# Layer 0 opening quad: order of the GpSimd sums and residual seeds, and the matching semaphore-count helpers

A Trainium2 kernel in raw Bass, reviewed for correctness before it was run.

## The reference

~~~python
import numpy as np
import jax
import jax.numpy as jnp
def _softmax(x, axis=-1):
    return jax.nn.softmax(x, axis=axis)
def _gelu(x):
    return jax.nn.gelu(x, approximate=True)
def _silu(x):
    return jax.nn.silu(x)
def _sigmoid(x):
    return jax.nn.sigmoid(x)
def _layernorm(x, axis=-1, eps=1e-05):
    m = jnp.mean(x, axis=axis, keepdims=True)
    v = jnp.var(x, axis=axis, keepdims=True)
    return (x - m) / jnp.sqrt(v + eps)
def _scatter_add(tgt, idx, src, axis=0):
    return tgt.at[idx].add(src)
def _segment_sum(src, seg, n):
    return jax.ops.segment_sum(src, seg, n)
kernel_name = 'mk_adaln_ffn_d2_seqx_r2_715063'
def setup_inputs(seed: int=0):
    np.random.seed(seed)
    _w = jnp.asarray
    def _rec_inputs():
        import jax
        import jax.numpy as jnp
        _rk = jax.random.key(seed)
        x = -0.000125 + 0.9999 * jax.random.normal(jax.random.fold_in(_rk, 1), (32, 128, 2048), jnp.float32)
        _lenS = 128 - jax.random.randint(jax.random.fold_in(_rk, 7), (32,), 0, max(1, 128 // 4) + 1, jnp.int32)
        _lenS2 = 128 - jax.random.randint(jax.random.fold_in(_rk, 8), (32,), 0, max(1, 128 // 4) + 1, jnp.int32)
        cond_128 = 0.0061147 + 1.02565 * jax.random.normal(jax.random.fold_in(_rk, 11), (32, 128), jnp.float32)
        fside_S_0 = -0.022604 + 0.987366 * jax.random.normal(jax.random.fold_in(_rk, 12), (128,), jnp.float32)
        return (x, cond_128, fside_S_0)
    x, cond_128, fside_S_0 = _rec_inputs()
    def _L0_cond_setup():
        import jax, jax.numpy as jnp
        import numpy as np
        K = 8
        T = 1.0
        D_EMBD = 128
        IN_C = 128
        OUT_C = 128
        BS = 32
        H = 2048
        HID = 128
        key = jax.random.key(seed)
        ks = jax.random.split(key, 10)
        s = lambda fan_in: 1.0 / np.sqrt(fan_in)
        return {'x': jax.random.normal(ks[0], (BS, IN_C, H), dtype=jnp.float32), 'embedding': jax.random.normal(ks[1], (BS, D_EMBD), dtype=jnp.float32), 'W0': jax.random.normal(ks[2], (D_EMBD, HID), dtype=jnp.float32) * s(D_EMBD), 'b0': jnp.zeros((HID,), dtype=jnp.float32), 'W1': jax.random.normal(ks[3], (HID, HID), dtype=jnp.float32) * s(HID), 'b1': jnp.zeros((HID,), dtype=jnp.float32), 'W2': jax.random.normal(ks[4], (HID, K), dtype=jnp.float32) * s(HID), 'b2': jnp.zeros((K,), dtype=jnp.float32), 'weight': jax.random.normal(ks[5], (K, OUT_C, IN_C, 1), dtype=jnp.float32) * s(IN_C), 'bias_k': jax.random.normal(ks[6], (K, OUT_C), dtype=jnp.float32) * 0.1}
    _L0_cond_all = _L0_cond_setup()
    _L0_cond_in = {k: v for k, v in _L0_cond_all.items() if k in ('W0', 'b0', 'W1', 'b1', 'W2', 'b2', 'weight', 'bias_k')}
    del _L0_cond_all
    def _L0_ffn_setup():
        import jax, jax.numpy as jnp
        import numpy as np
        key = jax.random.key(seed)
        k = jax.random.split(key, 6)
        x = jax.random.normal(k[0], (4, 1024, 2048), jnp.float32)
        W = jax.random.normal(k[1], (2048, 2048), jnp.float32) * 0.02
        bias = jax.random.normal(k[2], (2048,), jnp.float32) * 0.02
        A = jax.random.normal(k[3], (16, 16, 2048), jnp.float32) * 0.02
        Bf = jax.random.normal(k[4], (16, 2048, 16), jnp.float32) * 0.02
        coeffs = jax.random.uniform(k[5], (16,), jnp.float32)
        scales = jnp.full((16,), 0.5, jnp.float32)
        return {'x': x, 'W': W, 'bias': bias, 'A': A, 'Bf': Bf, 'coeffs': coeffs, 'scales': scales}
    _L0_ffn_all = _L0_ffn_setup()
    _L0_ffn_in = {k: v for k, v in _L0_ffn_all.items() if k in ('W', 'bias', 'A', 'Bf', 'coeffs', 'scales')}
    del _L0_ffn_all
    def _L1_cond_setup():
        import jax, jax.numpy as jnp
        import numpy as np
        from jax import lax
        N, C_IN, L = (32, 128, 2048)
        C_OUT, K, GROUPS = (128, 9, 4)
        C_DIM, PAD, STRIDE = (128, 4, 1)
        key = jax.random.key(seed)
        k1, k2, k3, k4, k5 = jax.random.split(key, 5)
        x = jax.random.normal(k1, (N, C_IN, L), dtype=jnp.float32)
        c = jax.random.normal(k2, (N, C_DIM), dtype=jnp.float32)
        weight = jax.random.normal(k3, (C_OUT, C_IN // GROUPS, K), dtype=jnp.float32)
        c_weight = jax.random.normal(k4, (C_OUT, C_DIM), dtype=jnp.float32)
        bias = jax.random.normal(k5, (C_OUT,), dtype=jnp.float32)
        return {'x': x, 'c': c, 'weight': weight, 'c_weight': c_weight, 'bias': bias}
    _L1_cond_all = _L1_cond_setup()
    _L1_cond_in = {k: v for k, v in _L1_cond_all.items() if k in ('weight', 'c_weight')}
    del _L1_cond_all
    def _L1_ffn_setup():
        import jax, jax.numpy as jnp
        import numpy as np
        B, L, H, Dh, M = (4, 1024, 16, 128, 512)
        D = H * Dh
        key = jax.random.key(seed)
        kx, ku, kd, kp = jax.random.split(key, 4)
        x = jax.random.normal(kx, (B, L, D), dtype=jnp.float32)
        up = jax.random.normal(ku, (H, Dh, M), dtype=jnp.float32)
        down = jax.random.normal(kd, (H, M, Dh), dtype=jnp.float32)
        perm = jax.random.permutation(kp, D)
        return {'x': x, 'up': up, 'down': down, 'perm': perm}
    _L1_ffn_all = _L1_ffn_setup()
    _L1_ffn_in = {k: v for k, v in _L1_ffn_all.items() if k in ('up', 'down', 'perm')}
    del _L1_ffn_all
    return {'x': x, 'cond_128': cond_128, 'fside_S_0': fside_S_0, 'L0_cond_W0': _L0_cond_in['W0'], 'L0_cond_b0': _L0_cond_in['b0'], 'L0_cond_W1': _L0_cond_in['W1'], 'L0_cond_b1': _L0_cond_in['b1'], 'L0_cond_W2': _L0_cond_in['W2'], 'L0_cond_b2': _L0_cond_in['b2'], 'L0_cond_weight': _L0_cond_in['weight'], 'L0_cond_bias_k': _L0_cond_in['bias_k'], 'L0_ffn_W': _L0_ffn_in['W'], 'L0_ffn_bias': _L0_ffn_in['bias'], 'L0_ffn_A': _L0_ffn_in['A'], 'L0_ffn_Bf': _L0_ffn_in['Bf'], 'L0_ffn_coeffs': _L0_ffn_in['coeffs'], 'L0_ffn_scales': _L0_ffn_in['scales'], 'L1_cond_weight': _L1_cond_in['weight'], 'L1_cond_c_weight': _L1_cond_in['c_weight'], 'L1_ffn_up': _L1_ffn_in['up'], 'L1_ffn_down': _L1_ffn_in['down'], 'L1_ffn_perm': _L1_ffn_in['perm']}
def reference(x, cond_128, fside_S_0, L0_cond_W0, L0_cond_b0, L0_cond_W1, L0_cond_b1, L0_cond_W2, L0_cond_b2, L0_cond_weight, L0_cond_bias_k, L0_ffn_W, L0_ffn_bias, L0_ffn_A, L0_ffn_Bf, L0_ffn_coeffs, L0_ffn_scales, L1_cond_weight, L1_cond_c_weight, L1_ffn_up, L1_ffn_down, L1_ffn_perm):
    import jax
    import jax.numpy as jnp
    def _L0_cond_ref(x, embedding, W0, b0, W1, b1, W2, b2, weight, bias_k):
        import jax, jax.numpy as jnp
        import numpy as np
        K = 8
        T = 1.0
        D_EMBD = 128
        IN_C = 128
        OUT_C = 128
        BS = 32
        H = 2048
        HID = 128
        h = jax.nn.gelu(embedding @ W0 + b0, approximate=False)
        h = jax.nn.gelu(h @ W1 + b1, approximate=False)
        att = jax.nn.softmax((h @ W2 + b2) / T, axis=-1)
        agg_w = jnp.einsum('bk,koi->boi', att, weight[..., 0])
        agg_b = att @ bias_k
        out = jnp.einsum('boi,bih->boh', agg_w, x) + agg_b[:, :, None]
        return out
    def _L0_ffn_ref(x, W, bias, A, Bf, coeffs, scales):
        import jax, jax.numpy as jnp
        import numpy as np
        out = jnp.einsum('bsd,od->bso', x, W) + bias
        xa = jnp.einsum('bsd,erd->ebsr', x, A)
        w = coeffs * scales
        upd = jnp.einsum('ebsr,eor,e->bso', xa, Bf, w)
        return out + upd
    def _L1_cond_ref(x, c, weight, c_weight, bias):
        import jax, jax.numpy as jnp
        import numpy as np
        from jax import lax
        N, C_IN, L = (32, 128, 2048)
        C_OUT, K, GROUPS = (128, 9, 4)
        C_DIM, PAD, STRIDE = (128, 4, 1)
        out = lax.conv_general_dilated(x, weight, window_strides=(STRIDE,), padding=[(PAD, PAD)], dimension_numbers=('NCH', 'OIH', 'NCH'), feature_group_count=GROUPS)
        ctx = jnp.einsum('nd,od->no', c, c_weight)
        out = out + ctx[:, :, None] + bias[None, :, None]
        return out
    def _L1_ffn_ref(x, up, down, perm):
        import jax, jax.numpy as jnp
        import numpy as np
        B, L, H, Dh, M = (4, 1024, 16, 128, 512)
        D = H * Dh
        b, l, Dm = x.shape
        h, d = (up.shape[0], up.shape[1])
        unperm = jnp.argsort(perm)
        t = x.reshape(b * l, Dm)
        t = t[:, perm]
        t = t.reshape(b * l, h, d)
        t = jnp.einsum('bhd,hdm->bhm', t, up)
        t = jax.nn.gelu(t, approximate=False)
        t = jnp.einsum('bhm,hmd->bhd', t, down)
        t = t.reshape(b * l, h * d)
        t = t[:, unperm]
        out = t.reshape(b, l, Dm)
        return out
    x = x + _L0_ffn_ref(_L0_cond_ref(x, cond_128, L0_cond_W0, L0_cond_b0, L0_cond_W1, L0_cond_b1, L0_cond_W2, L0_cond_b2, L0_cond_weight, L0_cond_bias_k), L0_ffn_W, L0_ffn_bias, L0_ffn_A, L0_ffn_Bf, L0_ffn_coeffs, L0_ffn_scales)
    x = x + _L1_ffn_ref(_L1_cond_ref(x, cond_128, L1_cond_weight, L1_cond_c_weight, fside_S_0), L1_ffn_up, L1_ffn_down, L1_ffn_perm)
    return x
_drawn_inputs = setup_inputs
def setup_inputs(seed=0):
    import zlib
    import numpy as np
    out = dict(_drawn_inputs(seed))
    spreads = {'L0_cond_b0': (0.0, 0.657),
     'L0_cond_b1': (0.0, 0.412),
     'L0_cond_b2': (0.0, 0.372),
     'L0_ffn_scales': (0.5, 0.6)}
    factors = {'L0_ffn_bias': 3.416, 'L0_ffn_coeffs': 5.354}
    for name, (base, spread) in spreads.items():
        noise = np.random.default_rng([zlib.crc32(name.encode()), seed]).standard_normal(out[name].shape)
        drawn = base * np.exp(spread * noise) if base else spread * noise
        out[name] = jnp.asarray(drawn.astype(out[name].dtype))
    for name, factor in factors.items():
        out[name] = (out[name] * factor).astype(out[name].dtype)
    return out
~~~

## The kernel before

This version passed the check below.

Parts that the change does not touch are left out, as marked.

~~~python
import concourse.bass as bass
from concourse import mybir
from contextlib import ExitStack
F32 = mybir.dt.float32
F32R = mybir.dt.float32r
I32 = mybir.dt.int32
ALU = mybir.AluOpType
ACT = mybir.ActivationFunctionType
AX = mybir.AxisListType
P = 128
NB, C, L = 32, 128, 2048
DC = L // P
HALF = L // 2
K = 8
ER = 256
KC = ER // P
G, GC, TAPS, S = 4, 32, 9, 4
Q = L // S
H, M = 16, 512
MC = M // P
RB = 512
BLOCKS = NB * C // RB
SB = RB // C
LEAD = 20
def wait(eng, sem, value):
    if isinstance(value, int) and value <= 0:
        return
    eng.wait_ge(sem, value)
def fp32(ap):
    return ap.bitcast(F32)
QUADS = 32
EARLY = 24
ITEMS = 14
RING = 6
LAST = QUADS * ITEMS
HALVES = ((0, 0), (1, 1), (0, 1), (1, 0))
TILES = 32
R11, R12, R21, R22 = range(4)
T_B11, T_B21, T_T2, T_T1, T_T3, T_T4, T_B22 = range(7)
def weight_chunk(up, down, n):
    return (up, down)[n % 2][:, n // 2, :]
class Shared:
    def __init__(self, nc, ctx):
        def sb(name, shape, dt=F32):
            return ctx.enter_context(nc.sbuf_tensor(name, shape, dt))
        def sem(name):
            return ctx.enter_context(nc.semaphore(name))
        self.kern = sb("kern", [P, L])
        self.u_s = sb("u_s", [P, L + 4])
        self.x1_s = sb("x1_s", [P, 2, HALF])
        self.cbias = sb("cbias", [P, G, NB])
        self.w_hi = [sb(f"w_hi{k}", [P, 4, 512], F32R) for k in range(7)]
        self.w_lo = [sb(f"w_lo{k}", [P, 4, 512], F32R) for k in range(7)]
        self.r_out = [[sem(f"r_out{p}{blk}") for blk in range(4)] for p in range(2)]
        self.cw_in, self.pad_ready = sem("cw_in"), sem("pad_ready")
        self.w_in = [sem(f"w_in{j}") for j in range(4)]
        self.wsplit_hi, self.wsplit_lo = sem("wsplit_hi"), sem("wsplit_lo")
        self.xp_in = [sem(f"xp_in{j}") for j in range(4)]
        self.xp = [self.u_s[:, j * (Q + 2):(j + 1) * (Q + 2)] for j in range(3)]
        self.t_s = [self.u_s[:, 2 * (Q + 2) + j * RB:2 * (Q + 2) + (j + 1) * RB] for j in range(2)]
    def load_group(self, eng, x1_d, xp, j, b, g):
        for s in range(S):
            eng.dma_start(xp[s * GC:(s + 1) * GC, 1:Q + 1],
                          x1_d[b, g * GC:(g + 1) * GC, s, :]).then_inc(self.xp_in[j], 16)
def chunk_of(tile):
    group, w = divmod(tile, 4)
    return 8 * (group % 2) + group // 2 + 4 * (w // 2), w % 2
def resident(tile):
    return tile % 8 in (0, 2)
def room(tile):
    return (tuple(range(10)) + tuple(range(10)) + (2, 3, 4, 5, 0, 8, 1, 9, 2, 3, 4, 5))[tile]
def moves(place, before=TILES):
    return sum(2 - resident(t) for t in range(before) if room(t) == place)
def sweep(q):
    return q // 8
def first_sweeps(q):
    return 0 <= q < QUADS // 2
def batch(q, j):
    return 4 * (q % 8) + j
def turn(q, j):
    order = (0, 2, 1, 3) if q == 0 else (1, 3, 0, 2)
    return 4 * q + order.index(j)
def sums_made(q, n, p):
    if q == 0 and n < 4:
        return 3 * p + n
    return 8 * q + 2 * (1, 3, 2, 4).index(n) + p + 1
def residuals(q, p, blk):
    if q == 0:
        return 2 * (R11, R12, R22, R21).index(blk) + p + 1
    return 8 * q + ((R11, 0), (R11, 1), (R22, 0), (R22, 1), (R21, 0), (R21, 1), (R12, 0), (R12, 1)).index((blk, p)) + 1
def layer0_block(nc, sh, x, cond_w, bias_k, cond_t, w0, b0, w1, b1, w2, b2, w_t, bias, lora_a, lora_b, coeffs, scales,
                 conv_w, ctx_w, fside, ident, up, down, aggb_d, aggw_d, weff_d, t_d, u_d, x1_d):
    with ExitStack() as ctx:
        def sb(name, shape, dt=F32, into=ctx):
            return into.enter_context(nc.sbuf_tensor(name, shape, dt))
        def sem(name):
            return ctx.enter_context(nc.semaphore(name))
        kern = sh.kern
        tw_hi, tw_lo = sh.w_hi, sh.w_lo
        x_n2 = sb("x_n2", [P, 2, HALF])
        raw_n1, raw_n2 = sb("raw_n1", [P, 2, HALF]), sb("raw_n2", [P, 2, HALF])
        agg, bc = sb("agg", [P, 4, P]), sb("bc", [P, 4, P])
        w2_s, b0_s, b1_s, b2_s = sb("w2_s", [P, K]), sb("b0_s", [P, 1]), sb("b1_s", [P, 1]), sb("b2_s", [NB, K])
        logits, expo = sb("logits", [NB, K]), sb("expo", [NB, K])
        peak, total, inverse = sb("peak", [NB, 1]), sb("total", [NB, 1]), sb("inverse", [NB, 1])
        co_s, sc_s, cs = sb("co_s", [P, KC]), sb("sc_s", [P, KC]), sb("cs", [P, KC])
        bk_s, aggb_s = sb("bk_s", [K, P]), sb("aggb_s", [NB, P])
        opening = ExitStack()
        b_hi, b_lo = sb("b_hi", [P, KC, L], F32R, opening), sb("b_lo", [P, KC, L], F32R, opening)
        a_hi = [sb(f"a_hi{j}", [P, KC, P], F32R, opening) for j in range(2)]
        a_lo = [sb(f"a_lo{j}", [P, KC, P], F32R, opening) for j in range(2)]
        a_s = [sb(f"a_s{j}", [P, KC, P], F32, opening) for j in range(2)]
        att16, id_s, mask, bd = (sb("att16", [NB, 16, K], F32, opening), sb("id0_s", [NB, NB], F32, opening),
                                 sb("mask", [P, 4], F32, opening), sb("bd", [P, NB, 4], F32, opening))
        cond_s, w0_s, w1_s = sb("cond_s", [P, NB], F32, opening), sb("w0_s", [P, P], F32, opening), sb("w1_s", [P, P], F32, opening)
        h0, h1 = sb("h0", [P, NB], F32, opening), sb("h1", [P, NB], F32, opening)
        opening.close()
        ring_hi = [sb(f"ring_hi{j}", [P, 4, P], F32R) for j in range(4)]
        ring_lo = [sb(f"ring_lo{j}", [P, 4, P], F32R) for j in range(2)]
        ring_hi += [sb(f"ring_hi{j}", [P, 4, P], F32R) for j in range(4, RING)]
        ring_lo += [sb(f"ring_lo{j}", [P, 4, P], F32R) for j in range(2, RING)]
        r_early = sb("r_early", [P, 4, 512])
        s1 = sb("s1", [P, 2, 512])
        mix = sb("mix", [P, 4, 256])
        ps_v = ctx.enter_context(nc.psum_tensor("ps_v", [P, 2, HALF], F32))
        ps_c = ctx.enter_context(nc.psum_tensor("ps_c0", [P, 4, 512], F32))
        experts = kern[:, HALF:L]
        aggw_stage = [agg[:].rearrange("p j o -> p (j o)"), bc[:].rearrange("p j o -> p (j o)"), kern[:, HALF:HALF + 512], kern[:, HALF + 512:L]]
        bias_s = kern[:, HALF:L]
        tmp = [kern[:, j * 512:(j + 1) * 512] for j in range(2)]
        b_s = [sh.u_s[:, 0:L], raw_n1[:].rearrange("p a n -> p (a n)")]
        wt = [sh.x1_s[:, 0, :], sh.x1_s[:, 1, :], x_n2[:, 0, :], x_n2[:, 1, :], raw_n2[:, 0, :], raw_n2[:, 1, :],
              sh.u_s[:, 0:HALF], sh.u_s[:, HALF:L], raw_n1[:, 0, :], raw_n1[:, 1, :]]
        acc = [ps_c[:, 2 * j:2 * j + 2, :].rearrange("p a n -> p (a n)") for j in range(2)]
        ps_h0, ps_h1 = ps_v[:, 0, 0:NB], ps_v[:, 0, P:P + NB]
        ps_lg, ps_b, ps_att = ps_v[0:NB, 1, 0:K], ps_v[0:NB, 0, 0:P], ps_v[:, 1, P:P + NB]
        ps_w = [ps_v[:, n // 2, n % 2 * 512:(n % 2 + 1) * 512] for n in range(4)]
        x_s = [sh.u_s[:, 0:HALF], x_n2[:, 0, :], sh.u_s[:, HALF:L], x_n2[:, 1, :]]
        raw = [raw_n1[:, 0, :], raw_n2[:, 0, :], raw_n1[:, 1, :], raw_n2[:, 1, :]]
        late = sh.x1_s[:].rearrange("p a (b n) -> p (a b) n", n=512)
        r_s = [[r_early[:, p, :], late[:, p, :], late[:, 2 + p, :], r_early[:, 2 + p, :]] for p in range(2)]
        ps_u, ps_y = [ps_c[:, p, :] for p in range(2)], [ps_c[:, 2 + p, :] for p in range(2)]
        ring_raw = [[raw[2 * p][:, 0:512], raw[2 * p][:, 512:1024], raw[2 * p][:, 0:512], s1[:, p, :],
                     raw[2 * p + 1][:, 0:512], raw[2 * p + 1][:, 512:1024], raw[2 * p][:, 512:1024]] for p in range(2)]
        first_s2 = [mix[:, 2 * p:2 * p + 2, :].rearrange("p a n -> p (a n)") for p in range(2)]
        w_stage = [x_n2[:, j // 2, j % 2 * 512:(j % 2 + 1) * 512] for j in range(4)]
        CW = G * 3 * P
        ctx_w_s, ctx_c_s, fs_s = kern[:, CW:CW + C], kern[:, CW + C:CW + C + NB], kern[:, CW + C + NB:CW + C + NB + G]
        scale_in, cond_in, mlp_in, const_in = (sem(n) for n in ("scale_in", "cond_in", "mlp_in", "const_in"))
        b_in = [sem(f"b_in{n}") for n in range(2 * KC)]
        a_in = [sem(f"a_in{j}") for j in range(2)]
        wt_moved = [sem(f"wt_moved{j}") for j in range(10)]
        mlp_mm, mlp_act, sm_step = sem("mlp_mm"), sem("mlp_act"), sem("sm_step")
        aggw_mm, aggw_ready, aggw_out, aggb_out = sem("aggw_mm"), sem("aggw_ready"), sem("aggw_out"), sem("aggb_out")
        bhi_ready, blo_ready = sem("bhi_ready"), sem("blo_ready")
        ahi_ready, alo_ready, tile_mm, tile_sum = sem("ahi_ready"), sem("alo_ready"), sem("tile_mm"), sem("tile_sum")
        t_ready, twhi_ready, twlo_ready = sem("t_ready"), sem("twhi_ready"), sem("twlo_ready")
        x_or_u_in, agg_in, u_out = ([sem(f"{n}{j}") for j in range(4)] for n in ("x_or_u_in", "agg_in", "u_out"))
        bias_in, r_set, u_mm, u_ready = sem("bias_in"), sem("r_set"), sem("u_mm"), sem("u_ready")
        s_ready, hi_ready, lo_ready, item_mm = sem("s_ready"), sem("hi_ready"), sem("lo_ready"), sem("item_mm")
        u_read, y_read = [sem(f"u_read{p}") for p in range(2)], [sem(f"y_read{p}") for p in range(2)]
        r_in = [[sem(f"r_in{p}{blk}") for blk in range(4)] for p in range(2)]
        tw_in = [sem(f"tw_in{j}") for j in range(2)]
        mix_in, mix_out = sem("mix_in"), sem("mix_out")
        ctx_in, cw_zero, ctx_mm = sem("ctx_in"), sem("cw_zero"), sem("ctx_mm")
        block = ctx.enter_context(nc.Block())
        a_v = lora_a.rearrange("(c p) d -> p c d", p=P)
        pieces = [(c, slice(half * HALF, (half + 1) * HALF)) for half in range(2) for c in range(KC)]
        def room_free(eng, place, before=TILES):
            users = [t for t in range(before) if room(t) == place]
            if place >= 6 and not users:
                eng.wait_ge(blo_ready, 2 * KC)
            elif users and resident(users[-1]):
                eng.wait_ge(twlo_ready, 7 * (users[-1] // 8 + 1))
            elif users:
                eng.wait_ge(wt_moved[place], 16 * moves(place, before))
        def freed_chunks(q, t):
            n = 2 * (ITEMS * (q - QUADS + 1) + t - 2)
            return range(n, n + 2) if 0 <= n < EARLY else ()
        def factor(q, k, p):
            return first_s2[p] if q == 0 and k == 2 else ring_raw[p][k]
        def half_cols(q):
            at = HALVES[sweep(q)][0] * HALF
            return slice(at, at + HALF)
        def x1_block(q, p, blk):
            n, sub = blk // 2, blk % 2
            return x1_d[batch(q, 2 * p + n), :, 2 * HALVES[sweep(q)][0] + sub, :]
        def mixes(q):
            return ((q % 8 - 1, 0), (q % 8 - 1, 1)) if 1 <= q % 8 <= 4 and q < 24 else ()
        def mix_count(q):
            return 8 * sweep(q) + 2 * (q % 8 - 1)
        def quads(slot, first=0):
            for q in range(-1, QUADS):
                for t in range(ITEMS):
                    if ITEMS * q + t >= first:
                        slot(q, t)
        @block.sync
        def _(sp):
            def load_a(c):
                dc, _ = chunk_of(2 * c)
                wait(sp, ahi_ready, c - 1)
                wait(sp, alo_ready, c - 1)
                sp.dma_start(a_s[c % 2][:], a_v[:, :, dc * P:(dc + 1) * P]).then_inc(a_in[c % 2], 16)
            def load_tile(t):
                dc, oh = chunk_of(t)
                room_free(sp, room(t), t)
                sp.dma_start(wt[room(t)], w_t[dc * P:(dc + 1) * P, oh * HALF:(oh + 1) * HALF]).then_inc(wt_moved[room(t)], 16)
            def load_x(q, j):
                b = batch(q, j)
                wait(sp, u_mm, turn(q - 1, j) + 1 if q else 0)
                if q:
                    sp.wait_ge(r_set, residuals(q - 1, j // 2, (R12, R21)[j % 2]))
                sp.dma_start(x_s[j], x[b, :, half_cols(q)]).then_inc(x_or_u_in[j], 16)
            def load_agg(q, j):
# ... lines 215 to 247 left out
            def load_raw(q, j):
# ... lines 249 to 253 left out
                sp.dma_start(raw[j], u_d[HALVES[sweep(q)][1], b, :, :]).then_inc(x_or_u_in[j], 16)
            def load_r(q, p, blk):
                sp.wait_ge(sh.r_out[p][blk], 16 * q)
                sp.dma_start(r_s[p][blk], x1_block(q, p, blk)).then_inc(r_in[p][blk], 16)
            def load_mix(q, i, c):
                oh, dh = HALVES[sweep(q) + 1]
# ... lines 260 to 270 left out
            def slot(q, t):
# ... lines 272 to 275 left out
                if not made:
                    if t in (0, 1):
                        load_r(q, t, R12)
                    if t in (2, 3):
                        load_r(q, t - 2, R21)
                if following:
                    if t in (2, 3):
# ... lines 283 to 285 left out
                elif q + 1 < QUADS:
                    if 7 <= t < 11:
                        load_raw(q + 1, (1, 3, 0, 2)[t - 7])
                    if t in (5, 6):
                        load_r(q + 1, t - 5, R11)
                    if t in (12, 13):
                        load_r(q + 1, t - 12, R22)
                if t == 13 and first_sweeps(q + 2):
                    for j in (1, 3, 0, 2):
# ... lines 295 to 297 left out
                if q == 25 and t in (4, 5):
                    if t == 4:
                        for p in range(2):
                            for blk in range(4):
                                sp.wait_ge(sh.r_out[p][blk], 16 * 25)
                        sp.wait_ge(sh.pad_ready, 3)
                    sh.load_group(sp, x1_d, sh.xp[t - 4], t - 4, 0, t - 4)
# ... lines 305 to 307 left out
            for p in range(2):
                sp.wait_ge(sh.r_out[p][R11], 16 * QUADS)
                sp.wait_ge(sh.r_out[p][R22], 16 * QUADS)
        @block.tensor
        def _(pe):
# ... lines 313 to 417 left out
        def _(act):
# ... lines 419 to 484 left out
            def split(g):
# ... lines 486 to 491 left out
                nc.scalar.activation(ring_hi[g % RING][:].rearrange("p a n -> p (a n)"), factor(q, k, p),
                                     ACT.Copy).then_inc(hi_ready, 1)
            def store_r(q, p, blk):
                if q < 0:
                    return
                if blk in (R11, R12):
                    act.wait_ge(y_read[p], 3 * q + (1 if blk == R11 else 3))
                else:
                    act.wait_ge(u_read[p], 4 * q + (3 if blk == R22 else 4))
                act.dma_start(x1_block(q, p, blk), r_s[p][blk]).then_inc(sh.r_out[p][blk], 16)
            def store_u(q, j):
                act.wait_ge(u_ready, turn(q, j) + 1)
# ... lines 504 to 524 left out
            def slot(q, t):
                if t in (4, 5):
                    store_r(q, t - 4, R11)
                if t in (10, 11):
                    store_r(q, t - 10, R22)
                if t in (12, 13):
                    store_r(q, t - 12, R21)
                if t in (0, 1):
                    store_r(q - 1, t, R12)
                if q == 0 and t == 0:
                    store_u(0, 1)
# ... lines 536 to 556 left out
            for p in range(2):
                store_r(QUADS - 1, p, R12)
        @block.gpsimd
        def _(pool):
# ... lines 561 to 568 left out
                b1, b2 = wt[room(8 * i)], wt[room(8 * i + 2)]
                b11, b12, b21, b22 = b1[:, 0:512], b1[:, 512:1024], b2[:, 0:512], b2[:, 512:1024]
                pool.wait_ge(tile_sum, 8 * i + 3)
                wait(pool, twlo_ready, 7 * i)
                nc.gpsimd.tensor_tensor(tmp[0], b22, b12, ALU.subtract).then_inc(t_ready, 1)
                pool.wait_ge(t_ready, 4 * i + 1)
                nc.gpsimd.tensor_tensor(b12, b12, b11, ALU.subtract).then_inc(t_ready, 1)
                pool.wait_ge(t_ready, 4 * i + 2)
                nc.gpsimd.tensor_tensor(tmp[1], b22, b12, ALU.subtract).then_inc(t_ready, 1)
                pool.wait_ge(t_ready, 4 * i + 3)
                pool.wait_ge(twlo_ready, 7 * i + 1)
                nc.gpsimd.tensor_tensor(b11, b21, tmp[1], ALU.subtract).then_inc(t_ready, 1)
            for i in range(4):
                make_t(i)
            def u_has_come(q, j):
                if first_sweeps(q):
                    pool.wait_ge(u_ready, turn(q, j) + 1)
                else:
                    pool.wait_ge(x_or_u_in[j], 16 * (q + 1))
            def u_is_stored(q, j):
                if first_sweeps(q):
                    pool.wait_ge(u_out[j], 16 * (q + 1))
            def sum1(q, p):
                a21, a22 = raw[2 * p + 1][:, 0:512], raw[2 * p + 1][:, 512:1024]
                u_has_come(q, 2 * p + 1)
                wait(pool, lo_ready, ITEMS * (q - 1) + 7 + p)
                if q == 0:
                    pool.wait_ge(tile_mm, TILES)
                nc.gpsimd.tensor_tensor(s1[:, p, :], a21, a22, ALU.add).then_inc(s_ready, 1)
            def sum3(q, p):
                a11, a21 = raw[2 * p][:, 0:512], raw[2 * p + 1][:, 0:512]
                u_has_come(q, 2 * p)
                u_is_stored(q, 2 * p + 1)
                pool.wait_ge(s_ready, sums_made(q, 1, p))
                nc.gpsimd.tensor_tensor(a21, a11, a21, ALU.subtract).then_inc(s_ready, 1)
            def sum2(q, p):
                a11 = raw[2 * p][:, 0:512]
                if q == 0:
                    u_has_come(q, 2 * p)
                    pool.wait_ge(s_ready, sums_made(q, 1, p))
                else:
                    u_is_stored(q, 2 * p)
                    pool.wait_ge(s_ready, sums_made(q, 3, p))
                    pool.wait_ge(lo_ready, ITEMS * q + p + 1)
                nc.gpsimd.tensor_tensor(factor(q, 2, p), s1[:, p, :], a11, ALU.subtract).then_inc(s_ready, 1)
            def sum4(q, p):
                a12, s2 = raw[2 * p][:, 512:1024], factor(q, 2, p)
                if q == 0:
                    u_is_stored(q, 2 * p)
                pool.wait_ge(s_ready, sums_made(q, 2, p))
                pool.wait_ge(lo_ready, ITEMS * q + 2 + p + 1)
                nc.gpsimd.tensor_tensor(a12, a12, s2, ALU.subtract).then_inc(s_ready, 1)
            def residual(q, p, blk):
                if not first_sweeps(q):
                    return
                j, sub = 2 * p + blk // 2, blk % 2
                here = slice(sub * 512, (sub + 1) * 512)
                pool.wait_ge(x_or_u_in[j], 16 * (q + 1))
                pool.wait_ge(bias_in, 16 * (sweep(q) + 1))
                wait(pool, sh.r_out[p][blk], 16 * q)
                if q == 0:
                    pool.wait_ge(tile_mm, TILES)
                    room_free(pool, 0)
                    room_free(pool, 1)
                nc.gpsimd.tensor_tensor(r_s[p][blk], x_s[j][:, here], bias_s[:, here], ALU.add).then_inc(r_set, 1)
            def mix_piece(q, c):
                n = mix_count(q) + c
                pool.wait_ge(mix_in, 32 * (n + 1))
                b11, b12, b21, b22 = (mix[:, m, :] for m in range(4))
                nc.gpsimd.tensor_tensor(b11, b12, b11, ALU.subtract).then_inc(t_ready, 1)
                pool.wait_ge(t_ready, 16 + 4 * n + 1)
                nc.gpsimd.tensor_tensor(b12, b22, b12, ALU.subtract).then_inc(t_ready, 1)
                pool.wait_ge(t_ready, 16 + 4 * n + 2)
                nc.gpsimd.tensor_tensor(b22, b22, b11, ALU.subtract).then_inc(t_ready, 1)
                pool.wait_ge(t_ready, 16 + 4 * n + 3)
                nc.gpsimd.tensor_tensor(b21, b21, b22, ALU.subtract).then_inc(t_ready, 1)
            def prepare_layer1(part):
                if part == 0:
                    pool.wait_ge(r_set, 8 * QUADS // 2)
                    nc.gpsimd.memset(kern[:, 0:CW], 0.0).then_inc(cw_zero, 1)
                    pool.dma_start(ctx_w_s, ctx_w).then_inc(ctx_in, 16)
                    pool.dma_start(ctx_c_s, cond_t).then_inc(ctx_in, 16)
                    for r in range(S):
                        pool.dma_start(fs_s[r * GC:(r + 1) * GC, :], fside).then_inc(ctx_in, 16)
                    pool.wait_ge(cw_zero, 1)
                    pool.wait_ge(u_mm, 4 * QUADS // 2)
                    nc.gpsimd.memset(sh.u_s[:, 0:1], 0.0).then_inc(sh.pad_ready, 1)
                    nc.gpsimd.memset(sh.u_s[:, Q + 1:Q + 3], 0.0).then_inc(sh.pad_ready, 1)
                    nc.gpsimd.memset(sh.u_s[:, 2 * Q + 3:2 * Q + 4], 0.0).then_inc(sh.pad_ready, 1)
                    return
                s = part - 1
                for tau in (-1, 0, 1):
                    lo, hi = max(0, 4 * tau + s - 4), min(S - 1, 4 * tau + s + 4)
                    kr = 4 - 4 * tau - s + lo
                    n = hi - lo + 1
                    dst = kern[s * GC:(s + 1) * GC, 0:CW].rearrange("p (g m) -> p g m", g=G)
                    off = (tau + 1) * P + lo * GC
                    pool.dma_start(dst[:, :, off:off + n * GC],
                                   conv_w[:, :, kr * GC:(kr + n) * GC]).then_inc(sh.cw_in, 16)
            def load_early(n):
                if n == 0:
                    pool.wait_ge(r_set, 8 * QUADS // 2)
                    pool.wait_ge(u_mm, 4 * QUADS // 2)
                wait(pool, sh.wsplit_lo, n - 3)
                pool.dma_start(w_stage[n % 4], weight_chunk(up, down, n)).then_inc(sh.w_in[n % 4], 16)
            def slot(q, t):
                if q >= 0:
                    if t in (0, 1):
                        sum4(q, t)
                    if q > 0 and t in (0, 1):
                        residual(q, t, R22)
                    if q > 0 and t in (1, 2):
                        residual(q, t - 1, R21)
                    if q > 0 and t in (2, 3):
                        residual(q, t - 2, R12)
                if q + 1 < QUADS:
                    if t in (7, 8):
                        residual(q + 1, t - 7, R11)
                    if q + 1 == 0 and t in (9, 11):
                        p = (t - 9) // 2
                        if p == 0:
                            residual(0, 0, R12)
                            residual(0, 1, R12)
                        sum1(0, p)
                        sum2(0, p)
                        residual(0, p, R22)
                        sum3(0, p)
                        if p == 1:
                            residual(0, 0, R21)
                            residual(0, 1, R21)
                    if q >= 0 and t in (9, 10):
                        sum1(q + 1, t - 9)
                    if q >= 0 and t in (11, 12):
                        sum3(q + 1, t - 11)
                    if q >= 0 and t in (12, 13):
                        sum2(q + 1, t - 12)
                if mixes(q) and t in (4, 10):
                    mix_piece(q, t // 10)
                if 17 <= q < 22 and t == 3:
                    prepare_layer1(q - 17)
                if q == QUADS - 2 and t == 8:
                    for n in range(4):
                        load_early(n)
                if q == QUADS - 1 and t == 2:
                    for n in range(4, EARLY):
                        load_early(n)
            quads(slot, -7)
        @block.vector
        def _(dve):
            dve.wait_ge(scale_in, 2 * 16)
            nc.vector.tensor_tensor(cs[:], co_s[:], sc_s[:], ALU.mult).then_inc(sm_step, 1)
            dve.wait_ge(sm_step, 1)
            def split_b(n):
                c, cols = pieces[n]
                dve.wait_ge(bhi_ready, n + 1)
                nc.vector.scalar_tensor_tensor(b_lo[:, c, cols], b_s[c][:, cols], cs[:, c:c + 1], fp32(b_hi[:, c, cols]),
                                               ALU.mult, ALU.subtract).then_inc(blo_ready, 1)
            def split_a(c):
                dve.wait_ge(ahi_ready, c + 1)
                wait(dve, tile_mm, 2 * c - 2)
                nc.vector.tensor_tensor(a_lo[c % 2][:], a_s[c % 2][:], fp32(a_hi[c % 2][:]),
                                        ALU.subtract).then_inc(alo_ready, 1)
            def add(t):
                dve.wait_ge(tile_mm, t + 1)
                dve.wait_ge(wt_moved[room(t)], 16 * (moves(room(t), t) + 1))
                nc.vector.tensor_tensor(wt[room(t)], acc[t % 2], wt[room(t)], ALU.add).then_inc(tile_sum, 1)
            def split_t(i, k, n):
                b1, b2 = wt[room(8 * i)], wt[room(8 * i + 2)]
                source = {T_B11: b1[:, 0:512], T_B21: b2[:, 0:512], T_B22: b2[:, 512:1024], T_T3: tmp[0],
                          T_T1: b1[:, 512:1024], T_T2: tmp[1], T_T4: b1[:, 0:512]}[k]
                dve.wait_ge(twhi_ready, 7 * i + n + 1)
                nc.vector.tensor_tensor(tw_lo[k][:, i, :], source, fp32(tw_hi[k][:, i, :]),
                                        ALU.subtract).then_inc(twlo_ready, 1)
            def softmax():
                dve.wait_ge(mlp_in, 6 * 16)
                dve.wait_ge(mlp_mm, 3)
                nc.vector.tensor_tensor(logits[:], ps_lg, b2_s[:], ALU.add).then_inc(sm_step, 1)
                dve.wait_ge(sm_step, 2)
                nc.vector.reduce_max(peak[:], logits[:], AX.X).then_inc(sm_step, 1)
                dve.wait_ge(sm_step, 3)
                nc.vector.tensor_scalar(logits[:], logits[:], peak[:], None, ALU.subtract).then_inc(sm_step, 1)
                dve.wait_ge(mlp_act, 3)
                nc.vector.reduce_sum(total[:], expo[:], AX.X).then_inc(sm_step, 1)
                dve.wait_ge(sm_step, 5)
                nc.vector.reciprocal(inverse[:], total[:]).then_inc(sm_step, 1)
                dve.wait_ge(sm_step, 6)
                nc.vector.tensor_scalar(att16[:], expo[:].unsqueeze(1).to_broadcast([NB, 16, K]), inverse[:], None,
                                        ALU.mult).then_inc(sm_step, 1)
            def spread_att():
                dve.wait_ge(const_in, 6 * 16)
                dve.wait_ge(mlp_mm, 4)
                nc.vector.tensor_tensor(bd[:], ps_att.unsqueeze(2).to_broadcast([P, NB, 4]),
                                        mask[:].unsqueeze(1).to_broadcast([P, NB, 4]), ALU.mult).then_inc(sm_step, 1)
            def take_u(q, j):
                n = turn(q, j)
                dve.wait_ge(u_mm, n + 1)
                dve.wait_ge(agg_in[j], 32 * (q + 1))
                if q == 0:
                    room_free(dve, (8, 4, 9, 5)[j])
                else:
                    dve.wait_ge(lo_ready, ITEMS * (q - 1) + (11 if j % 2 else 13) + j // 2)
                    dve.wait_ge(u_out[j], 16 * q)
                nc.vector.tensor_tensor(raw[j].rearrange("p (c o) -> p c o", o=P),
                                        ps_v[:, n % 2, :].rearrange("p (c o) -> p c o", o=P),
                                        bc[:, j, :].unsqueeze(1).to_broadcast([P, 8, P]), ALU.add).then_inc(u_ready, 1)
            def split(g):
                q, t = divmod(g, ITEMS)
                k, p = t // 2, t % 2
                dve.wait_ge(hi_ready, g + 1)
                wait(dve, item_mm, g - RING + 1)
                nc.vector.tensor_tensor(ring_lo[g % RING][:].rearrange("p a n -> p (a n)"), factor(q, k, p),
                                        fp32(ring_hi[g % RING][:].rearrange("p a n -> p (a n)")),
                                        ALU.subtract).then_inc(lo_ready, 1)
            split_a(0)
            for n in range(2 * KC):
                split_b(n)
            split_a(1)
            for c in range(DC):
                if c >= 1 and c + 1 < DC:
                    split_a(c + 1)
                add(2 * c)
                if c % 4 == 2:
                    split_t(c // 4, T_B22, 2)
                elif c % 4 == 3 and c < DC - 1:
                    split_t(c // 4, T_T2, 5)
                if c == DC - 1:
                    split(0)
                    split(1)
                add(2 * c + 1)
                if c == DC - 2:
                    take_u(0, 0)
                    take_u(0, 2)
                if c == DC - 1:
                    split_t(c // 4, T_T2, 5)
                if c == 1:
                    softmax()
                if c == 2:
                    spread_att()
                for n, k in (((0, T_B11),), ((1, T_B21),), ((3, T_T3), (4, T_T1)), ((6, T_T4),))[c % 4]:
                    split_t(c // 4, k, n)
            def take(g):
                q, t = divmod(g, ITEMS)
                k, p = t // 2, t % 2
                blk = (R11, R11, R12, R22, R22, R21, R12)[k]
                on_u = k in (0, 2, 4, 5)
                bank = ps_u[p] if on_u else ps_y[p]
                dve.wait_ge(item_mm, g + 1)
                if k in (0, 2, 3, 5):
                    if first_sweeps(q):
                        dve.wait_ge(r_set, residuals(q, p, blk))
                    else:
                        dve.wait_ge(r_in[p][blk], 16 * (q - 15))
                elif k in (1, 6):
                    dve.wait_ge(u_read[p], 4 * q + (1 if k == 1 else 2))
                else:
                    dve.wait_ge(y_read[p], 3 * q + 2)
                nc.vector.tensor_tensor(r_s[p][blk], bank, r_s[p][blk], ALU.add).then_inc((u_read if on_u else y_read)[p], 1)
            def split_tw(n, k, part):
                dve.wait_ge(twhi_ready, 28 + 7 * (n - 1) + k + 1)
# ... lines 828 to 858 left out
def layer1_block(nc, sh, x1_d, up, down, perm, ident, z_d, y_d, out):
    with ExitStack() as ctx:
        def sb(name, shape, dt=F32):
            return ctx.enter_context(nc.sbuf_tensor(name, shape, dt))
        def sem(name):
            return ctx.enter_context(nc.semaphore(name))
        def bank(name, n=1):
            return ctx.enter_context(nc.psum_tensor(name, [P, n, 512], F32))
# ... lines 867 to 908 left out
        STEPS = BLOCKS * H
# ... lines 910 to 915 left out
        CHUNKS = 2 * H
# ... lines 917 to 991 left out
        def _(sp):
# ... lines 993 to 1059 left out
            for p in range(2):
                for blk in range(4):
                    sp.wait_ge(sh.r_out[p][blk], 16 * QUADS)
            drive(sp, step)
            finish()
# ... lines 1065 to 1268 left out
        def _(dve):
# ... lines 1270 to 1293 left out
            def take_z(k, h):
                u, j, b, g = conv_unit(k, h)
                dve.wait_ge(zt_done, u + 1)
                if isinstance(k, int) and u == 0:
                    for p in range(2):
                        for blk in range(4):
                            dve.wait_ge(sh.r_out[p][blk], 16 * QUADS)
                if g == 0:
                    q = (h + LEAD) // G
# ... lines 1303 to 1369 left out
def build(nc, x, cond_t, fside, w0, b0, w1, b1, w2, b2, cond_w, bias_k, w_t, bias, lora_a, lora_b, coeffs, scales,
          conv_w, ctx_w, up, down, perm, ident, out):
    def scratch(name, shape):
        return nc.dram_tensor(name, shape, F32, kind="Internal").ap()
# ... lines 1374 to 1385 left out
def kernel(**inputs):
# ... lines 1387 to 1421 left out
    for name, a in arrays.items():
        a = np.ascontiguousarray(a)
        feed[f"in_{name}"] = a
        args.append(nc.dram_tensor(f"in_{name}", a.shape, mybir.dt.from_np(a.dtype), kind="ExternalInput").ap())
    out = nc.dram_tensor("out_0_dram", (NB, C, L), F32, kind="ExternalOutput").ap()
# ... lines 1427 to 1430 left out
~~~

## The change

For the first quad, the residual seeds (x plus bias) no longer wait behind the in-place difference sum3, which has to wait for the u stores to reach DRAM. GpSimd now makes sum1, sum2 and all remaining residuals for both pairs first, and both sum3 calls come last. `sums_made` and `residuals` are rewritten so that every consumer's wait on `s_ready` and `r_set` follows the new order.

~~~diff
--- before.py
+++ after.py
@@ -81,13 +81,13 @@
     order = (0, 2, 1, 3) if q == 0 else (1, 3, 0, 2)
     return 4 * q + order.index(j)
 def sums_made(q, n, p):
     if q == 0 and n < 4:
-        return 3 * p + n
+        return 2 * p + n if n < 3 else 5 + p
     return 8 * q + 2 * (1, 3, 2, 4).index(n) + p + 1
 def residuals(q, p, blk):
     if q == 0:
-        return 2 * (R11, R12, R22, R21).index(blk) + p + 1
+        return ((R11, 0), (R11, 1), (R12, 0), (R12, 1), (R22, 0), (R21, 0), (R21, 1), (R22, 1)).index((blk, p)) + 1
     return 8 * q + ((R11, 0), (R11, 1), (R22, 0), (R22, 1), (R21, 0), (R21, 1), (R12, 0), (R12, 1)).index((blk, p)) + 1
 def layer0_block(nc, sh, x, cond_w, bias_k, cond_t, w0, b0, w1, b1, w2, b2, w_t, bias, lora_a, lora_b, coeffs, scales,
                  conv_w, ctx_w, fside, ident, up, down, aggb_d, aggw_d, weff_d, t_d, u_d, x1_d):
     with ExitStack() as ctx:
@@ -690,13 +690,13 @@
                             residual(0, 0, R12)
                             residual(0, 1, R12)
                         sum1(0, p)
                         sum2(0, p)
-                        residual(0, p, R22)
-                        sum3(0, p)
+                        residual(0, p, (R22, R21)[p])
+                        residual(0, p, (R21, R22)[p])
                         if p == 1:
-                            residual(0, 0, R21)
-                            residual(0, 1, R21)
+                            sum3(0, 0)
+                            sum3(0, 1)
                     if q >= 0 and t in (9, 10):
                         sum1(q + 1, t - 9)
                     if q >= 0 and t in (11, 12):
                         sum3(q + 1, t - 11)
~~~

## The check

The check is the build for the chip, then a run in the instruction-level simulator with its race detector on. The run must end, and the outputs must be finite and agree with the reference within bounds. The ways it can end:

A. it passes
B. a data race: two accesses to the same memory (SBUF, PSUM or DRAM) that nothing orders, a PSUM bank conflict among them
C. a semaphore race: a wait that different increments can meet, or an increment or clear that is not ordered with a wait and can change what the wait sees
D. deadlock or hang: instructions wait on each other for ever, whether the build finds the cycle, the simulator stops, or the run times out
E. NaN or inf turns up in an output or on the way
F. wrong values: finite, but they differ from the reference by more than the check allows
G. a read of memory that was never written or still holds another tile's data, or an access out of bounds
H. the build refuses the kernel: no space, an operand or instruction that the hardware rules do not allow, or a check of the builder such as low-precision accumulation
I. the chip stops the program with an error

## The review, before the run

**Count of `s_ready` for q=0.** The new GpSimd order is sum1(0,0), sum2(0,0), sum1(0,1), sum2(0,1), sum3(0,0), sum3(0,1), which gives counts 1 to 6. `2 * p + n if n < 3 else 5 + p` yields 1, 2, 3, 4, 5, 6 in that order. sum4 still gives 7 and 8, and quad 1 starts at 9. Safe.

**Count of `r_set` for q=0.** R11 is made at t=7 and t=8 (1, 2), and both R12 follow at t=9 (3, 4). `(R22, R21)[p]` then `(R21, R22)[p]` give R22 p0 = 5, R21 p0 = 6, R21 p1 = 7, R22 p1 = 8. The new tuple lists exactly this. Quad 1 starts at 9. Safe as counting.

**In-place sums.** sum3 overwrites a21 after sum1 has read it, through `pool.wait_ge(s_ready, sums_made(q, 1, p))`. It overwrites only after the store, through `u_is_stored(q, 2 * p + 1)`. For q=0, sum2 writes `first_s2`, so a11 is intact for the later sum3. `take_u` for quad 1 waits on `lo_ready` 11 to 14, which lies behind the splits of the sum3 factors. Safe.

**Deadlock.** The residuals now need fewer events than before. The last ones follow sum1(0,1) and sum2(0,1), which need `u_ready` 4 but no u store. `take(7)` now waits for `r_set` 8 instead of 6, and no sum3 stands before that count. sum3(0,0) still needs only `u_out[1]`, stored in ScalarE slot (0,0), and sum3(0,1) needs `u_out[3]` as before. No new cycle is visible.

**Destinations of the residuals.** R21 sits in `late[:, 2 + p]`, which is the `wt[1]` storage. Each q=0 residual waits for `tile_mm` 32 and, through `room_free` of rooms 0 and 1, `twlo_ready` 28. Safe.

**Reuse of `x_s[j]`: the place that deserves the least trust.** Two residuals read each x buffer, from `j, sub = 2 * p + blk // 2, blk % 2`. R11 and R12 read the even buffer; R21 reads columns 0:512 and R22 reads columns 512:1024 of the odd one. The sync engine refills the buffer in `load_x` after

`sp.wait_ge(r_set, residuals(q - 1, j // 2, (R12, R21)[j % 2]))`

This wait names one residual per buffer and therefore assumes that R21 is the later reader of the odd buffer. That holds for q ≥ 1 (R22 = 3, 4; R21 = 5, 6), for the old q=0 order (R22 = 5, 6; R21 = 7, 8), and for the new p=0 (5 then 6).

It does not hold for the new p=1. `load_x(1, 3)` waits for `residuals(0, 1, R21)` = 7, while `residual(0, 1, R22)` is number 8 and still has to read `x_s[3][:, 512:1024]`. The refill writes all of `x_s[3]`, that is `x_n2[:, 1, :]`.

The other wait in `load_x`, `u_mm` ≥ turn(0,3)+1 = 4, covers only TensorE's reads. The visible prefetch order is `(1, 3, 0, 2)`, so an earlier wait for buffer 1 reaches only 6. GpSimd program order does not help, because the wait is released when instruction 7 completes and instruction 8 is the reader. That reader's own wait on `x_or_u_in[3]` ≥ 16 was met by the first load and does not hold the second back.

The DMA write and the GpSimd read are therefore unordered. The sync engine is likely already blocked on count 7 when it arrives, so late arrival does not hide it. A race detector should report it even if DMA latency lets the read finish first. Without the detector, the risk is that part of the residual takes the next batch's x.

**Shapes, dtypes, space, numerics.** No operand or allocation changed and the arithmetic is the same. Nothing new for the build.

Chances: A 5%, B 84%, C 4%, D 2%, E 0.5%, F 3%, G 1%, H 0.3%, I 0.2%.

Forecast: B.

## The result

The version failed with a data race.

~~~text
RaceCondition: Single-core race (core 0)
WRITE(x_n2) without proper synchronization with prior op READ(x_n2) which is Pool instruction #45, but this WRITE is only synchronized with Pool instructions through #44. The current op is SDMA packets on HWDGE queue of SP (qSPDynamicHW) engines 0,1,2,3,4,5,6,7,8,9,10,11,12,13,14,15 (#74 on engine 0).
Prior Instruction I-11075 :  PL TensorTensor wait:S[twlo_ready]>=28 out=[dt.float32@r_early_set+1536:[[2048, 128], [1, 512]]] in=[dt.float32@x_n2_set+1536:[[2048, 128], [1, 512]], dt.float32@kern_set+1536:[[2048, 128], [1, 512]]] op=AluOpType.add  update:S[r_set]++1
Current Instruction I-194 :  SP DMACopy wait:S[r_set]>=7 out=[dt.float32@x_n2_set+1024:[[2048, 128], [1, 1024]]] in=[dt.float32@in_x_set+1835008:[[2048, 128], [1, 1024]]] queue=qSPDynamicHW mode=Copy oob_is_err=True cce_op=AluOpType.bypass single_packet=False ant_dge_precooked=True  update:S[x_or_u_in3]+=16
~~~

## The repair

A later version passed the same check. Against the failing version:

~~~diff
--- before.py
+++ after.py
@@ -80,19 +80,19 @@
 def turn(q, j):
     order = (0, 2, 1, 3) if q == 0 else (1, 3, 0, 2)
     return 4 * q + order.index(j)
 def sums_made(q, n, p):
     if q == 0 and n < 4:
         return 2 * p + n if n < 3 else 5 + p
     return 8 * q + 2 * (1, 3, 2, 4).index(n) + p + 1
 def residuals(q, p, blk):
     if q == 0:
-        return ((R11, 0), (R11, 1), (R12, 0), (R12, 1), (R22, 0), (R21, 0), (R21, 1), (R22, 1)).index((blk, p)) + 1
+        return ((R11, 0), (R11, 1), (R12, 0), (R12, 1), (R22, 0), (R21, 0), (R22, 1), (R21, 1)).index((blk, p)) + 1
     return 8 * q + ((R11, 0), (R11, 1), (R22, 0), (R22, 1), (R21, 0), (R21, 1), (R12, 0), (R12, 1)).index((blk, p)) + 1
 def layer0_block(nc, sh, x, cond_w, bias_k, cond_t, w0, b0, w1, b1, w2, b2, w_t, bias, lora_a, lora_b, coeffs, scales,
                  conv_w, ctx_w, fside, ident, up, down, aggb_d, aggw_d, weff_d, t_d, u_d, x1_d):
     with ExitStack() as ctx:
         def sb(name, shape, dt=F32, into=ctx):
             return into.enter_context(nc.sbuf_tensor(name, shape, dt))
         def sem(name):
             return ctx.enter_context(nc.semaphore(name))
         kern = sh.kern
@@ -685,20 +685,20 @@
                     if t in (7, 8):
                         residual(q + 1, t - 7, R11)
                     if q + 1 == 0 and t in (9, 11):
                         p = (t - 9) // 2
                         if p == 0:
                             residual(0, 0, R12)
                             residual(0, 1, R12)
                         sum1(0, p)
                         sum2(0, p)
-                        residual(0, p, (R22, R21)[p])
-                        residual(0, p, (R21, R22)[p])
+                        residual(0, p, R22)
+                        residual(0, p, R21)
                         if p == 1:
                             sum3(0, 0)
                             sum3(0, 1)
                     if q >= 0 and t in (9, 10):
                         sum1(q + 1, t - 9)
                     if q >= 0 and t in (11, 12):
                         sum3(q + 1, t - 11)
                     if q >= 0 and t in (12, 13):
                         sum2(q + 1, t - 12)
~~~

## Which parts matter

Each of these was run through the same check:

- only the part of the repair at lines 89 to 89 (from `return ((R11, 0), (R11, 1), (R12, 0), (R12, 1), (R22, 0), (R21, 0), (R`) of the failing version: passed the check
- only the part of the repair at lines 694 to 695 (from `residual(0, p, (R22, R21)[p])`) of the failing version: failed with a data race, as before

## Why

**The lines at fault.** The odd x buffer of each pair has two GpSimd readers. In `residual`, `j, sub = 2 * p + blk // 2, blk % 2` sends R21 to columns 0:512 of `x_s[2 * p + 1]` and R22 to columns 512:1024. The refill in `load_x` waits for only one of them:

`sp.wait_ge(r_set, residuals(q - 1, j // 2, (R12, R21)[j % 2]))`

That is enough only while R21 is the later reader. The change broke this for pair 1 of quad 0 with `residual(0, p, (R22, R21)[p])` and `residual(0, p, (R21, R22)[p])`. For p=1 these issue R21 first and R22 second.

**The counts.** On `r_set` the new order is R11 = 1, 2; R12 = 3, 4; R22 p0 = 5; R21 p0 = 6; R21 p1 = 7; R22 p1 = 8. The new tuple in `residuals` states this order truthfully, so the fault is not a miscount. `load_x(1, 3)` asks for R21 p1 and gets 7. In the passing version before, it got 8, and R22 p1 was 6.

**The message, decoded.**
- The write starts at `x_n2_set+1024` for 1024 elements, which is `x_s[3]`. Its source offset is 1835008 = 7 × 128 × 2048, so it loads batch 7 = `batch(1, 3)`. Its wait is `S[r_set]>=7`.
- The read takes `x_n2_set+1536` (the upper half of `x_s[3]`) and `kern_set+1536` (the upper half of `bias_s`). It writes `r_early_set+1536`, which is `r_s[1][R22]`. This is `residual(0, 1, R22)`, the eighth increment.

Count 7 orders the DMA behind Pool instructions through #44 only, and the reader is Pool #45. The other wait in `load_x`, `u_mm` ≥ 4, concerns TensorE. The reader's own wait on `x_or_u_in[3]` was satisfied by the first load, so it orders nothing against the second.

**The repair.** The full repair issues R22 and then R21 for both pairs, and swaps the last two tuple entries to R22 p1 = 7, R21 p1 = 8. `load_x(1, 3)` then waits for 8, the last reader of its buffer. R21 is again the later reader everywhere, so this is a cure.

**What the part runs decide.**
- The tuple alone passed. With the issue order unchanged, `load_x(1, 3)` waits for 8, the real completion of R22 p1, so both reads are covered. The raised wait is what removes the reported race.
- The two issue lines alone failed with a data race. There R22 p1 is really seventh and R21 p1 eighth, but `residuals(0, 1, R21)` still returns 7. The lower-half read of `x_s[3]` is then the one left uncovered. The message of that run is not printed.

**The tuple alone is not a clean fix.** It misnames the order: `take(7)` would wait for 7 for R22 p1, which really arrives eighth. The check did not object. One possible reason is that VectorE has already passed a split of a sum3 factor before `take(7)`, since sum3 follows all the residuals on GpSimd. The VectorE slot order is left out above, so this is not settled. The issue lines bring program order and tuple back into agreement.

**What has nothing to do with it.** `sums_made` and the move of both `sum3` calls to the end are unchanged by the repair. Another fix that keeps the new order would let `load_x` wait for the larger of the two residual counts of its buffer (not run).

## On a chip

It could do real harm: part of `r_s[1][R22]` could take x of batch 7 in place of batch 3, giving finite wrong values and no error. By the Trainium skill's "DMA: Bandwidth & Descriptors", the first byte of such a DMA comes after about 0.6 µs, while the rate of about 2.6 cycles per element in its "GPSIMD Engine Reference" puts a 512-element two-input add at about 1.1 µs, so the two can overlap. Whether they do depends on timing, and no chip run is shown.

## The review in hindsight

The review named the fault exactly, and its forecast was right.

The deciding step was to treat the wait in `load_x` as an assumption about order: it "names one residual per buffer and therefore assumes that R21 is the later reader of the odd buffer". It then tested that assumption for q ≥ 1, for the old q=0 order and for each pair of the new one. That isolated p=1, with 7 waited for and reader number 8 still to come.

It also ruled out what might have ordered the pair by accident: `u_mm`, the earlier wait for buffer 1, GpSimd program order and the reader's own `x_or_u_in[3]` wait. The tool's two instructions are the two it named.

Finding both helpers correct as counts did not end its search, and the fault lay past that point. Its remark that the sync engine is "likely already blocked on count 7" was not shown by the visible code, but the forecast did not depend on it.

## What to carry to other kernels

When instructions that increment one semaphore are reordered, a helper that maps each name to its new count is not enough. List every wait that uses one name to stand for several readers, and check that this name is still the last of them in every pair and every special trip. After the repair, check that the helper's table and the program order agree: here the table edit alone passed the check while naming two counts the wrong way round.
